# A change to a kernel

A Trainium2 kernel in raw Bass. Each change is traced through the code before it is run; then its result is given, and at the end why.

## The inputs

From the reference program:

~~~python
kernel_name = 'mk_seq_preln_d1_jaxref_r8_0b323a'
~~~

The reference program's inputs, by name, type and shape:

~~~text
L0_attn_x: float32 [16, 512, 128]
L0_attn_Wk: float32 [128, 128]
L0_attn_bk: float32 [128]
L0_attn_Wq: float32 [128, 128]
L0_attn_bq: float32 [128]
L0_attn_Wv: float32 [128, 128]
L0_attn_bv: float32 [128]
L0_attn_Wbeta: float32 [16, 128]
L0_attn_bbeta: float32 [16]
L0_attn_conv_k: float32 [128, 4]
L0_attn_conv_q: float32 [128, 4]
L0_attn_conv_v: float32 [128, 4]
L0_attn_rms_w: float32 [8]
L0_attn_Wout: float32 [128, 128]
L0_attn_bout: float32 [128]
L0_ffn_gate_w: float32 [8, 128]
L0_ffn_experts_gate_up: float32 [8, 352, 128]
L0_ffn_experts_down: float32 [8, 128, 176]
L0_ffn_shared_gate_w: float32 [352, 128]
L0_ffn_shared_up_w: float32 [352, 128]
L0_ffn_shared_down_w: float32 [128, 352]
L0_ffn_shared_expert_gate_w: float32 [1, 128]
~~~

## The kernel

This version passes the check below. Parts that the changes do not touch are left out, as marked.

~~~python
from contextlib import ExitStack
import numpy as np
import concourse.bass as bass
from concourse import mybir
F32 = mybir.dt.float32
ALU = mybir.AluOpType
ACT = mybir.ActivationFunctionType
AX = mybir.AxisListType
P = 128
B, L, D = 16, 512, 128
H, DH = 16, 8
GB = 4
CT = 32
SUB = 16
HALVES = CT // SUB
NJ = 4
TOK = NJ * CT
SEGS = L // TOK
STEPS = (B // GB) * SEGS
NCH = GB * TOK // SUB
TAPS = 4
E, I, SI = 8, 176, 352
IR = I - P
FB = E + E // 2 + 3
REST = (0, 64)
GCOLS = 480
SRC = SUB - 1
OFF = [NCH * sum(SRC - r for r in range(s)) for s in range(SRC + 1)]
NG = OFF[SRC] // GCOLS
EPS_LN, EPS_RMS, EPS_NORM = 1e-5, 1e-6, 1e-6
PRIMED = 48
CONSTS = dict(ident=P, blockones=P, repsel=GB * P, batchmask=GB, headmask=P, groupmask=P, diagmask=P, halfmask=HALVES,
              coef=SEGS * NJ * CT, tri_before=SEGS * NJ, neg_inv_tri=SEGS * NJ * CT)
WEIGHTS = dict(wproj=4 * P, bproj=4, convw=3 * TAPS, rmsw=1, wout=P, bout=P, gate=E + 1,
               gateup=FB * 2 * P, down=(2 * E + 3) * P)
def done(n):
    return n + (1 + PRIMED)
# ... lines 38 to 40 left out
    def at(self, a, k=0):
        return self.t * a + (a * self.c + k)
    def back(self, k):
        return Step(self.t, self.c - k)
FFN = [("x2T", 0, "act"), ("logits", 0, "dve")]
for _k in range(FB):
    FFN += [("gate", _k, "act"), ("up", _k, "dve")]
for _t in range(NJ):
    FFN += [("down", 3 * _t + _q, "dve") for _q in range(3)]
FFN_BANKS = 3
PREP = [("xT", "act"), ("k", "act"), ("q", "act"), ("v", "act"), ("beta", "act"), ("knorm", "act"), ("qnorm", "act")]
PREP += [(f"gram{r}", "act") for r in range(NG)]
def turn(items, q):
# ... lines 54 to 76 stand in the diff
def steps(eng, body):
    body(Step(0, 0), 0, interleave(True, False, False))
    body(Step(0, 1), 1, interleave(True, True, False))
    for s in range(2, SEGS):
        body(Step(0, s), s, interleave(True, True, True))
    with eng.Fori(SEGS, STEPS - 1, SEGS) as t:
        for s in range(SEGS):
            body(Step(t, s), s, interleave(True, True, True))
    body(Step(0, STEPS), 0, interleave(False, True, True))
    body(Step(0, STEPS + 1), 1, interleave(False, False, True))
def over(ap, axis, n):
    a = ap.unsqueeze(axis)
    shape = list(a.shape)
    shape[axis] = n
    return a.to_broadcast(shape)
def delta_rule_moe_block(nc, x, consts, weights, out):
    with ExitStack() as ctx:
# ... lines 94 to 117 left out
        wgu = cut(w_all, WEIGHTS, "gateup").rearrange("p (k x d) -> p k x d", k=FB, x=2)
        wdown = cut(w_all, WEIGHTS, "down").rearrange("p (k d) -> p k d", d=D)
# ... lines 120 to 122 left out
        xin = sb("xin", 2, NJ, D)
        xb = sb("xb", 2, NJ, D)
        stat = sb("stat", NJ, 6)
        mv = sb("mv", NJ, 2)
        rstd = sb("rstd", NJ)
        xn = sb("xn", NJ, D)
        xT = sb("xT", GB, TOK)
        pre = sb("pre", 3, GB, TAPS - 1 + TOK)
        cv = sb("cv", 3, GB, TOK)
        sq = sb("sq", 2, GB * TOK)
        beta = sb("beta", GB, TOK)
        K = sb("K", 2, GB, TOK)
        Q = sb("Q", 2, GB, TOK)
        X = sb("X", 2, 2, GB, TOK)
        G = sb("G", OFF[SRC])
        tmp = sb("tmp", 2, NCH, SRC)
# ... lines 139 to 154 left out
        osum = sb("osum", H)
        orms = sb("orms", H)
        on = sb("on", P)
        oT = sb("oT", P)
        x1 = sb("x1", 2, NJ, D)
        stat2 = sb("stat2", NJ, 6)
        mv2 = sb("mv2", NJ, 2)
        rstd2 = sb("rstd2", NJ)
        x2n = sb("x2n", NJ, D)
# ... lines 164 to 175 left out
        hid = sb("hid", FB, NJ * P)
# ... lines 177 to 182 left out
        def count(name, engine):
            counting[name] = (sem(name), engine)
            return counting[name][0]
        carried, var_ready, xn_ready, conv_done, units, solved = (
            count(n, "dve") for n in ("carried", "var_ready", "xn_ready", "conv_done", "units", "solved"))
        s_sb, w_sb, ux_sb, z_sb, o_summed, o_normed, x1_ready = (
            count(n, "dve") for n in ("s_sb", "w_sb", "ux_sb", "z_sb", "o_summed", "o_normed", "x1_ready"))
        var2_ready, x2n_ready, ffn_dve, logits_off, mix_ready = (
            count(n, "dve") for n in ("var2_ready", "x2n_ready", "ffn_dve", "logits_off", "mix_ready"))
# ... lines 192 to 199 stand in the diff
        d_prep, d_solve, d_rec, d_ffn, p_prep, p_ffn = (
            sem(n) for n in ("d_prep", "d_solve", "d_rec", "d_ffn", "p_prep", "p_ffn"))
        def prime(eng, who):
            for s, w in counting.values():
                if w == who:
                    eng.sem_inc(s, PRIMED)
        class Chain:
            def __init__(self, eng, s, each):
                self.eng, self.s, self.each, self.k = eng, s, each, 0
            def start(self, n, k=0):
                self.n, self.k = n, k
            def step(self, ins):
                ins.then_inc(self.s, 1)
                self.k += 1
                return self.k
            def wait(self, k=None):
                self.eng.wait_ge(self.s, self.n.at(self.each, self.k if k is None else k))
            def link(self, ins):
                self.step(ins)
                self.wait()
        def plain(eng):
            eng.sem_inc(passed, 1)
        block = ctx.enter_context(nc.Block())
        @block.sync
        def _(sp):
            for s in y_out:
                sp.sem_inc(s, 16)
            sp.dma_start(c_all[:, :], consts).then_inc(const_in, 16)
            sp.dma_start(xin[:, 0], x[0]).then_inc(x_in[0], 16)
            sp.dma_start(w_all[:, :], weights).then_inc(weight_in, 16)
            def load(n, u):
                sp.wait_ge(xn_ready, done(n.at(1, -2)))
                sp.wait_ge(xb_ready, done(n.at(1, -2)))
                sp.dma_start(xin[:, u], x[n.at(1)]).then_inc(x_in[u], 16)
            def store(n, u):
                sp.wait_ge(y_ready, done(n.at(NJ, NJ - 1)))
                sp.dma_start(out[n.at(1)], x1[:, u]).then_inc(y_out[u], 16)
# ... lines 237 to 246 left out
        def _(pe):
# ... lines 248 to 251 left out
            def prep(n, q):
# ... lines 253 to 257 left out
                if name == "xT":
                    pe.wait_ge(xn_ready, done(n.at(1)))
                    for j in range(NJ):
                        mm = pe.transpose(ps_prep[:, j * P:(j + 1) * P], xn[:, j, :], ident)
# ... lines 262 to 267 left out
                    mm = pe.matmul(ps_prep[:, :], blockones, sq[:, q - 5, :], start=True, stop=True)
                else:
                    r = q - 7
                    need = max(s for s in range(SRC) if OFF[s] < (r + 1) * GCOLS)
                    pe.wait_ge(gram_done, done(n.at(SRC, need)))
                    mm = pe.matmul(ps_prep[:, 0:GCOLS], blockones, G[:, r * GCOLS:(r + 1) * GCOLS], start=True, stop=True)
                mm.then_inc(prep_ps, 1)
            def keys(n, j):
                pe.wait_ge(u_sb, done(n.at(2 * NJ, 2 * j - 1)))
                pe.wait_ge(q_staged, done(n.at(NJ, j)))
                pe.transpose(ps_a[:, 0:P], KS[:, j % 2].rearrange("p b t -> p (b t)"), ident).then_inc(k_ps, 1)
            def scores(n, j):
                if j == 0:
                    pe.wait_ge(x1_ready, done(n.at(NJ, -1)))
                elif j == 1:
                    pe.wait_ge(s_sb, done(n.at(NJ, 0)))
                else:
                    pe.wait_ge(x1_ready, done(n.at(NJ, j - 2)))
                for b in range(GB):
                    mm = pe.matmul(ps_b[:, b * P:(b + 1) * P], KX[:, j % 2, b].rearrange("p h t -> p (h t)"),
                                   QX[:, j % 2, b].rearrange("p g t -> p (g t)"), start=True, stop=True)
                mm.then_inc(s_ps, 1)
            def new_values(n, s, j, h):
                c = 2 * j + h
                if h == 0:
                    pe.wait_ge(sx_staged, done(n.at(NJ, j)))
                    pe.wait_ge(kt_sb, done(n.at(NJ, j)))
                if c:
                    pe.wait_ge(w_sb, done(n.at(2 * NJ, c - 1)))
# ... lines 297 to 304 left out
            def add_states(bank, j, u, first):
                for g in range(4):
                    r = slice(32 * g, 32 * g + 32)
                    for b in range(GB):
                        mm = pe.matmul(bank[r, 32 * b:32 * b + 32], KTb[:, j % 2, b, r], u[:, r], start=first and b == 0,
                                       stop=False, skip_group_check=True)
                return mm
            def state(n, s, j, h):
                pe.wait_ge(u_sb, done(n.at(2 * NJ, 2 * j + h)))
                pe.wait_ge(k_spread, done(n.at(NJ, j)))
                if j == 0 and h == 0:
                    pe.wait_ge(w_sb, done(n.at(2 * NJ, -1)))
                add_states(ps_w, j, Uh[:, h, :], s == 0 and j == 0 and h == 0).then_inc(w_ps, 1)
            def replicate(n, j):
                pe.wait_ge(u_summed, done(n.at(2 * NJ, 2 * j)))
                if j < NJ - 1:
                    pe.wait_ge(s_sb, done(n.at(NJ, j + 1)))
                else:
                    pe.wait_ge(x1_ready, done(n.at(NJ, j - 1)))
                for b in range(GB):
                    mm = pe.matmul(ps_b[:, b * P:(b + 1) * P], repsel[:, b, :], UF[:, :], start=True, stop=True)
                mm.then_inc(rep_ps, 1)
            def outputs(n, s, j):
                pe.wait_ge(ux_sb, done(n.at(NJ, j)))
                pe.wait_ge(z_sb, done(n.at(NJ, j - 1)))
                fresh = s == 0 and j == 0
                for b in range(GB):
                    r = slice(CT * b, CT * (b + 1))
                    if not fresh:
                        pe.matmul(ps_b[r, 0:P], QS[:, j % 2, b, :], Wm[:, 2 * j % 4, b, :], start=True, stop=False,
                                  skip_group_check=True)
                        pe.matmul(ps_b[r, 0:P], QZ[:, j % 2, b, :], Zm[:, j % 2, b, :], start=False, stop=False,
                                  skip_group_check=True)
                    for g in range(4):
                        mm = pe.matmul(ps_b[r, 32 * g:32 * g + 32], ST[:, j % 2, b, g, :], UX[:, b, 32 * g:32 * g + 32],
                                       start=fresh and g == 0, stop=g == 3, skip_group_check=True)
                mm.then_inc(o_ps, 1)
            def average(n, s, j):
                pe.wait_ge(u_summed, done(n.at(2 * NJ, 2 * j + 1)))
# ... lines 344 to 348 left out
            def project_out(n, j):
                pe.wait_ge(oT_sb, done(n.at(NJ, j)))
                pe.matmul(ps_b[:, 0:P], oT[:, :], wout_s[:, :], start=True, stop=True).then_inc(xo_ps, 1)
            def ffn(n, q):
                name, k, _ = FFN[q]
                bank = ps_f[q % FFN_BANKS]
                if q >= FFN_BANKS:
                    p, m = q - FFN_BANKS, n
                else:
                    p, m = max(r for r in range(len(FFN)) if r % FFN_BANKS == q), n.back(1)
                who = FFN[p][-1]
                pe.wait_ge(ffn_act if who == "act" else ffn_dve, done(m.at(per(FFN, who), turn(FFN, p))))
                if name == "x2T":
                    pe.wait_ge(x2n_ready, done(n.at(1)))
                    for j in range(NJ):
                        mm = pe.transpose(bank[:, j * P:(j + 1) * P], x2n[:, j, :], ident)
                elif name == "logits":
                    pe.wait_ge(ffn_act, done(n.at(per(FFN, "act"), 0)))
                    for j in range(NJ):
                        mm = pe.matmul(bank[:, j * 16:j * 16 + E + 1], x2T[:, j * P:(j + 1) * P], wgate, start=True, stop=True)
                elif name in ("gate", "up"):
                    mm = pe.matmul(bank[:, :], wgu[:, k, name == "up", :], x2T[:, :], start=True, stop=True)
                else:
                    j, part = k // 3, k % 3
                    pe.wait_ge(ffn_dve, done(n.at(per(FFN, "dve"), FB)))
                    cols = slice(j * P, (j + 1) * P)
                    if part < 2:
                        for e in range(4 * part, 4 * part + 4):
                            o = bank[:, (e % 4) * D:(e % 4 + 1) * D]
# ... lines 378 to 380 left out
                    else:
                        for s in range(3):
                            mm = pe.matmul(bank[:, 0:D], hid[:, FB - 3 + s, cols], wdown[:, 2 * E + s, :], start=s == 0, stop=s == 2)
                mm.then_inc(ffn_ps, 1)
            def body(n, s, items):
                rec, f, u, rs = n.back(1), n.back(2), s % 2, (s - 1) % SEGS
                for item in items:
                    kind, j = item[0], item[1]
                    if kind == "prep":
                        prep(n, j)
                    elif kind == "keys":
                        keys(rec, j)
                    elif kind == "S":
                        scores(rec, j)
                    elif kind == "u":
                        new_values(rec, rs, j, item[2])
                    elif kind == "w":
                        state(rec, rs, j, item[2])
                    elif kind == "rep":
                        replicate(rec, j)
                    elif kind == "O":
                        outputs(rec, rs, j)
                    elif kind == "Z":
                        average(rec, rs, j)
                    elif kind == "oT":
                        turn_o(rec, j)
                    elif kind == "xout":
                        project_out(rec, j)
                    elif kind == "ffn":
                        ffn(f, j)
            steps(pe, body)
        @block.scalar
        def _(act):
# ... lines 414 to 418 left out
            def prep(n, q):
                name = PREP[q][0]
                act.wait_ge(prep_ps, done(n.at(len(PREP), q)))
                if name == "xT":
                    ins = act.activation(xT[:, :, :].rearrange("p b (j t) -> p j b t", j=NJ),
                                         ps_prep[:, :].rearrange("p (j b t) -> p j b t", j=NJ, b=GB), ACT.Copy)
                elif q < 4:
                    if q == 1:
                        act.wait_ge(carried, done(n.at(1)))
# ... lines 428 to 434 stand in the diff
                    ins = act.activation(sq[:, q - 5, :], ps_prep[:, :], ACT.Sqrt)
                else:
                    r = q - 7
                    ins = act.copy(G[:, r * GCOLS:(r + 1) * GCOLS], ps_prep[:, 0:GCOLS])
                ins.then_inc(prep_act, 1)
            def root(n, ready_, std, made):
                act.wait_ge(ready_, done(n.at(1)))
                act.activation(std[:, :], std[:, :], ACT.Sqrt, bias=eps[:, 0:1]).then_inc(made, 1)
            def shapes(n):
                act.wait_ge(conv_done, done(n.at(1)))
                act.wait_ge(prep_ps, done(n.at(len(PREP), -NG - 1)))
                for x_ in range(2):
                    act.activation(sq[:, x_, :], cv[:, x_].rearrange("p b t -> p (b t)"), ACT.Square).then_inc(squares, 1)
                act.activation(cv[:, 2], cv[:, 2], ACT.Silu).then_inc(v_silu, 1)
            def stage(n, u, j):
                act.wait_ge(solved, done(n.at(1)))
                act.wait_ge(u_ps, done(n.at(2 * NJ, 2 * (j - 2) + 1)))
                t = slice(CT * j, CT * (j + 1))
                act.copy(SX[:, j % 2, 0], X[:, u, 0, :, t])
                act.mul(SX[:, j % 2, 1], X[:, u, 1, :, t], -1.0).then_inc(sx_staged, 1)
            def keys(n, j):
                act.wait_ge(k_ps, done(n.at(NJ, j)))
                act.wait_ge(k_spread, done(n.at(NJ, j - 1)))
                act.copy(KT[:, :], ps_a[:, 0:P]).then_inc(kt_sb, 1)
            def new_values(n, j, h):
                act.wait_ge(u_ps, done(n.at(2 * NJ, 2 * j + h)))
                act.wait_ge(w_ps, done(n.at(2 * NJ, 2 * (j - 1) + h)))
                act.wait_ge(u_summed, done(n.at(2 * NJ, 2 * (j - 1))))
                act.activation(Uh[:, h, :], ps_a[:, 0:P], ACT.Copy, scale=halfmask[:, h:h + 1]).then_inc(u_sb, 1)
            def outputs(n, j):
# ... lines 465 to 470 stand in the diff
                act.wait_ge(oT_ps, done(n.at(NJ, j)))
                act.wait_ge(xo_ps, done(n.at(NJ, j - 1)))
                act.copy(oT[:, :], ps_b[:, 0:P]).then_inc(oT_sb, 1)
            def ffn(n, q):
                name, k, who = FFN[q]
                bank = ps_f[q % FFN_BANKS]
                if name == "logits":
                    act.wait_ge(logits_off, done(n.at(1)))
# ... lines 479 to 482 left out
                act.wait_ge(ffn_ps, done(n.at(len(FFN), q)))
                if name == "x2T":
                    act.copy(x2T[:, :], bank[:, :]).then_inc(ffn_act, 1)
                else:
                    act.wait_ge(ffn_dve, done(n.at(per(FFN, "dve"), 1 + k - 2)))
                    act.activation(silu[:, k % 2, :], bank[:, :], ACT.Silu).then_inc(ffn_act, 1)
            def body(n, s, items):
                rec, f, u, rs = n.back(1), n.back(2), s % 2, (s - 1) % SEGS
                for item in items:
                    kind, j = item[0], item[1]
                    if kind == "ln1":
                        root(n, var_ready, rstd, std_ready)
                    elif kind == "ln2":
                        root(f, var2_ready, rstd2, std2_ready)
                    elif kind == "prep":
                        prep(n, j)
                    elif kind == "conv":
                        shapes(n)
                    elif kind == "stage":
                        stage(rec, 1 - u, j)
                    elif kind == "keys":
                        keys(rec, j)
                    elif kind == "u":
# ... lines 506 to 511 stand in the diff
                        ffn(f, j)
            steps(act, body)
        @block.vector
        def _(dve):
            prime(dve, "dve")
            dve.memset(eps[:, 0:1], EPS_LN)
            dve.memset(eps[:, 1:2], EPS_RMS)
            dve.memset(pre[:, :, :, :], 0.0)
# ... lines 520 to 524 left out
            dve.tensor_scalar(wout_s[:, :], wout, rmsw, None, ALU.mult).then_inc(ready, 1)
            dve.wait_ge(ready, 2)
            prep_chain = Chain(dve, d_prep, 3 + 9 + 4)
            solve_chain = Chain(dve, d_solve, 2 * SRC - 1)
            rec_chain = Chain(dve, d_rec, NJ)
            ffn_chain = Chain(dve, d_ffn, 3 + 7)
            def carry(n, s):
                dve.wait_ge(conv_done, done(n.at(1, -1)))
                if s == 0:
# ... lines 534 to 540 stand in the diff
                plain(dve)
                for j in range(NJ):
# ... lines 543 to 548 stand in the diff
                    ins = dve.tensor_scalar(dst[:, j, :], src[:, j, :], mv_[:, j, 0:1], rstd_[:, j:j + 1],
                                            ALU.subtract, ALU.mult)
# ... lines 551 to 561 stand in the diff
                    for x_ in range(3):
                        taps = pre[:, x_, :, j:j + TOK]
                        w = convw[:, x_, j:j + 1]
                        if j == 0:
                            ins = dve.tensor_scalar(cv[:, x_], taps, w, None, ALU.mult)
                        else:
                            prep_chain.wait(3 + 3 * (j - 1) + x_ + 1)
                            ins = dve.scalar_tensor_tensor(out=cv[:, x_], in0=taps, scalar=w, in1=cv[:, x_], op0=ALU.mult, op1=ALU.add)
                        if j < TAPS - 1:
                            prep_chain.step(ins)
                ins.then_inc(conv_done, 1)
            def unit(n, u, x_):
                dve.wait_ge(prep_act, done(n.at(len(PREP), 5 + x_)))
                dst = (K, Q)[x_]
                dve.wait_ge(q_staged, done(n.at(NJ, -NJ - 1)))
                prep_chain.start(n, 12 + 2 * x_)
                prep_chain.link(dve.tensor_scalar(sq[:, x_, :], sq[:, x_, :], EPS_NORM, None, ALU.add))
# ... lines 579 to 596 stand in the diff
                dve.wait_ge(s_ps, done(n.at(NJ, j)))
                dve.wait_ge(o_ps, done(n.at(NJ, j - 2)))
                dve.tensor_tensor(ST[:, j % 2].rearrange("p b g t -> p (b g) t"), ps_b[:, :].rearrange("p (a t) -> p a t", t=CT),
                                  over(coef[:, NJ * s + j, :], 1, GB * 4),
                                  ALU.mult).then_inc(s_sb, 1)
            def by_head(dst, bank):
                return dve.tensor_tensor(dst.rearrange("p b (g d) -> p b g d", g=4),
                                         over(bank[:, 0:GB * 32].rearrange("p (b d) -> p b d", b=GB), 2, 4),
                                         over(blockones.rearrange("p (g d) -> p g d", g=4), 1, GB), ALU.mult)
            def state(n, j, h):
                c = 2 * j + h
                dve.wait_ge(o_ps, done(n.at(NJ, j - 1)))
                dve.wait_ge(w_ps, done(n.at(2 * NJ, c)))
                by_head(Wm[:, (c + 1) % 4], ps_w).then_inc(w_sb, 1)
            def replicate(n, j):
                dve.wait_ge(rep_ps, done(n.at(NJ, j)))
                dve.wait_ge(o_ps, done(n.at(NJ, j - 1)))
                dve.tensor_tensor(UX[:, :, :], ps_b[:, :].rearrange("p (b d) -> p b d", b=GB), over(diagmask, 1, GB),
                                  ALU.mult).then_inc(ux_sb, 1)
# ... lines 616 to 624 stand in the diff
                dve.wait_ge(oT_ps, done(n.at(NJ, j - 1)))
                dve.tensor_tensor(on[:, :].rearrange("p (h i) -> p h i", i=DH), ps_b[:, 0:P].rearrange("p (h i) -> p h i", i=DH),
                                  over(orms[:, :], 2, DH), ALU.mult).then_inc(o_normed, 1)
            def residual(n, u, j):
                dve.wait_ge(xo_ps, done(n.at(NJ, j)))
                dve.wait_ge(xb_ready, done(n.at(1)))
                if j == 0:
                    dve.wait_ge(y_out[u], half(n, u, 16))
# ... lines 633 to 648 stand in the diff
                ffn_chain.link(dve.tensor_tensor(score[:, :, 0:E], lexp[:, :, :], over(lsum[:, :], 2, E), ALU.mult))
                plain(dve)
                for j in range(NJ):
                    ins = dve.max(top[:, j, :], score[:, j, 0:E])
                ffn_chain.link(ins)
                ffn_chain.link(dve.tensor_copy(want[:, :, 0:2], top[:, :, 0:2]))
                plain(dve)
                for j in range(NJ):
                    ins = dve.match_replace(left[:, j, :], want[:, j, :], score[:, j, :], 0.0)
                ffn_chain.link(ins)
                dve.tensor_tensor(mixw[:, :, 0:E], score[:, :, 0:E], left[:, :, 0:E], ALU.subtract)
                dve.wait_ge(exp_done, done(n.at(2, 1)))
                dve.tensor_scalar(mixw[:, :, E], share[:, :], 0.5, 0.5, ALU.mult, ALU.add).then_inc(mix_ready, 1)
            def ffn(n, q):
                name, k, who = FFN[q]
                bank = ps_f[q % FFN_BANKS]
                if who != "dve":
# ... lines 666 to 672 stand in the diff
                else:
                    j, part = k // 3, k % 3
                    if k == 0:
                        dve.wait_ge(mix_ready, done(n.at(1)))
                    dve.wait_ge(y_ready, done(n.at(NJ, j - 2)))
                    if part < 2:
                        e = slice(4 * part, 4 * part + 4)
                        dve.tensor_tensor(wsum[:, j % 2, e, :], bank[:, :].rearrange("p (e d) -> p e d", d=D),
                                          over(mixw[:, j, e], 2, D), ALU.mult).then_inc(ffn_dve, 1)
                    else:
                        dve.tensor_scalar(wsum[:, j % 2, E, :], bank[:, 0:D], mixw[:, j, E:E + 1], None, ALU.mult).then_inc(ffn_dve, 1)
            def body(n, s, items):
                rec, f, u, rs = n.back(1), n.back(2), s % 2, (s - 1) % SEGS
                for item in items:
                    kind, j = item[0], item[1]
                    if kind == "carry":
# ... lines 689 to 700 stand in the diff
                        state(rec, j, item[2])
                    elif kind == "rep":
# ... lines 703 to 714 stand in the diff
        @block.gpsimd
        def _(pool):
# ... lines 717 to 723 stand in the diff
                pool.wait_ge(x1_ready, done(n.at(NJ, -NJ - 1)))
                pool.tensor_tensor(xb[:, u], xin[:, u], over(bout, 1, NJ), ALU.add).then_inc(xb_ready, 1)
            def mix(n, u):
                pool.wait_ge(prep_act, done(n.at(len(PREP), 4)))
                pool.wait_ge(v_silu, done(n.at(1)))
                pool.wait_ge(units, done(n.at(2, 1)))
                pool.wait_ge(sx_staged, done(n.at(NJ, -NJ - 1)))
                prep_chain.start(n)
# ... lines 732 to 748 stand in the diff
                t = slice(CT * j, CT * (j + 1))
                s = j % 2
                plain(pool)
                pool.tensor_copy(KS[:, s], K[:, u, :, t])
                for b in range(GB):
                    pool.tensor_tensor(KX[:, s, b], over(K[:, u, b, t], 1, 4), headmask.rearrange("p (h t) -> p h t", t=CT), ALU.mult)
                    pool.tensor_tensor(QX[:, s, b], over(Q[:, u, b, t], 1, 4), groupmask.rearrange("p (h t) -> p h t", t=CT), ALU.mult)
                pool.tensor_copy(QS[:, s], Q[:, u, :, t])
                pool.tensor_tensor(QZ[:, s], Q[:, u, :, t], over(neg_inv_tri[:, NJ * rs + j, :], 1, GB), ALU.mult).then_inc(q_staged, 1)
            def spread(n, j):
                pool.wait_ge(z_ps, done(n.at(NJ, j - 2)))
                pool.wait_ge(kt_sb, done(n.at(NJ, j)))
                pool.tensor_tensor(KTb[:, j % 2], over(KT[:, :], 1, GB), over(batchmask, 2, P), ALU.mult).then_inc(k_spread, 1)
            def usum(n, s, j):
# ... lines 763 to 765 left out
                pool.tensor_tensor(UF[:, :], Uh[:, 0, :], Uh[:, 1, :], ALU.add).then_inc(u_summed, 1)
                pool.wait_ge(u_summed, done(n.at(2 * NJ, 2 * j)))
                pool.tensor_tensor(UZ[:, :], UF[:, :], tri_before[:, NJ * s + j:NJ * s + j + 1].to_broadcast([P, P]), ALU.mult).then_inc(u_summed, 1)
            def combine(n, u, j):
                pool.wait_ge(ffn_dve, done(n.at(per(FFN, "dve"), 1 + FB + 3 * j + 2)))
                w = wsum[:, j % 2]
                ffn_chain.start(n, 4 * j)
                ffn_chain.link(pool.tensor_tensor(w[:, 0:4, :], w[:, 0:4, :], w[:, 4:8, :], ALU.add))
                ffn_chain.link(pool.tensor_tensor(w[:, 0:2, :], w[:, 0:2, :], w[:, 2:4, :], ALU.add))
                ffn_chain.step(pool.tensor_tensor(w[:, 0, :], w[:, 0, :], w[:, 1, :], ALU.add))
                ffn_chain.link(pool.tensor_tensor(w[:, E, :], w[:, E, :], x1[:, u, j, :], ALU.add))
                pool.tensor_tensor(x1[:, u, j, :], w[:, 0, :], w[:, E, :], ALU.add).then_inc(y_ready, 1)
            def body(n, s, items):
                rec, f, u, rs = n.back(1), n.back(2), s % 2, (s - 1) % SEGS
                for item in items:
                    kind, j = item[0], item[1]
                    if kind == "ln1":
# ... lines 783 to 788 stand in the diff
                        spread(rec, j)
                    elif kind == "usum":
                        usum(rec, rs, j)
                    elif kind == "ffn" and FFN[j][0] == "down" and FFN[j][1] % 3 == 2:
                        combine(f, u, FFN[j][1] // 3)
            steps(pool, body)
def half(n, u, k):
    return n.at(8, k - 8 * u)
def constants():
    p, c = np.arange(P)[:, None], np.arange(P)[None, :]
    tri = lambda n: n * (n + 1) / 2.0
    first = CT * np.arange(SEGS * NJ)
    s, t = p[:, :, None] % CT, np.arange(CT)[None, None, :]
    f = first[None, :, None]
    parts = dict(
# ... lines 804 to 812 left out
        tri_before=tri(first[None, :] + p % CT),
# ... lines 814 to 816 left out
def kernel(**inputs):
    import concourse.bacc as _bacc
    from concourse.bass_utils import run_bass_kernel_spmd as _run
    a = {k: np.asarray(v) for k, v in inputs.items()}
    rep = lambda v: np.repeat(v, DH, axis=0)
    gu = np.zeros((D, FB, 2, P), np.float32)
# ... lines 823 to 831 left out
    for s in range(3):
        m = min(P, SI - P * s)
        for z, w in enumerate((a["L0_ffn_shared_gate_w"], a["L0_ffn_shared_up_w"])):
            gu[:, FB - 3 + s, z, :m] = w[P * s:P * s + m].T
        dn[:m, 2 * E + s] = a["L0_ffn_shared_down_w"][:, P * s:P * s + m].T
    parts = dict(
        wproj=np.concatenate([a["L0_attn_Wk"].T, a["L0_attn_Wq"].T, a["L0_attn_Wv"].T, rep(a["L0_attn_Wbeta"]).T], axis=1),
        bproj=np.stack([a["L0_attn_bk"], a["L0_attn_bq"], a["L0_attn_bv"], rep(a["L0_attn_bbeta"])], axis=1),
# ... lines 840 to 845 left out
        down=dn.reshape(P, -1),
# ... lines 847 to 852 left out
    args = [nc.dram_tensor(k, v.shape, F32, kind="ExternalInput").ap() for k, v in arrays.items()]
    args.append(nc.dram_tensor("out_y", (STEPS, P, NJ, D), F32, kind="ExternalOutput").ap())
# ... lines 855 to 858 left out
~~~

## The check

Each version is built for the chip and then run in the instruction-level simulator with its race detector on. The run must end, and the outputs must be finite and agree with the reference within bounds. A version can fail by a data race, a semaphore race, a deadlock, NaN or inf, wrong values, a read of memory that it has not written, or a refusal by the build. The simulator fills memory that was never written with NaN and refuses most reads of bytes that still belong to an earlier tile.

## Change 1, to the kernel above

~~~diff
--- before.py
+++ after.py
@@ -54,23 +54,32 @@
     return sum(x[-1] == items[q][-1] for x in items[:q])
 def per(items, who):
     return sum(x[-1] == who for x in items)
-def spaced(first, last, items):
+def spaced(kind, items):
+    first, last = PLACES[kind]
     return [(first + (last - first) * k / max(1, len(items) - 1), x) for k, x in enumerate(items)]
+PLACES = dict(ln1=(0.0, 0.0), xn1=(0.02, 0.02), project=(0.04, 0.13), conv=(0.135, 0.135), norms=(0.25, 0.27), mix=(0.275, 0.275),
+              cross=(0.28, 0.4), sums=(0.32, 0.5), solve=(0.5, 0.9),
+              ln2=(0.0, 0.0), xn2=(0.015, 0.015), head=(0.02, 0.03), route=(0.06, 0.06), hidden=(0.04, 0.6), down=(0.61, 0.99))
+CHUNK_START, CHUNK_LENGTH = 0.0, 0.2
+BEHIND = dict(stage=0.0, keys=0.02, S=0.04, u0=0.05, w0=0.08, u1=0.10, usum=0.12, w1=0.13, rep=0.14, Z=0.16, O=0.18, osum=0.2,
+              onorm=0.22, oT=0.23, xout=0.25)
 def prep_thread():
-    return (spaced(0.0, 0.01, [("carry", 0), ("ln1", 0)]) + spaced(0.04, 0.13, [("prep", q) for q in range(5)])
-            + [(0.135, ("conv", 0))] + spaced(0.25, 0.27, [("prep", 5), ("prep", 6)]) + [(0.275, ("mix", 0))]
-            + spaced(0.42, 0.56, [("prep", q) for q in range(7, 7 + NG)]) + spaced(0.57, 0.97, [("solve", s) for s in range(SRC)]))
+    return (spaced("ln1", [("carry", 0), ("ln1", 0)]) + spaced("xn1", [("xn1", 0)])
+            + spaced("project", [("prep", q) for q in range(5)]) + spaced("conv", [("conv", 0)])
+            + spaced("norms", [("prep", 5), ("prep", 6)]) + spaced("mix", [("mix", 0)])
+            + spaced("cross", [("cross", s) for s in range(SRC)]) + spaced("sums", [("prep", q) for q in range(7, 7 + NG)])
+            + spaced("solve", [("solve", s) for s in range(2 * SRC)]))
 def rec_thread():
-    out = [("stage", 0), ("keys", 0), ("S", 0)]
+    out = []
     for j in range(NJ):
-        last = [(x, j - 1) for x in ("rep", "O", "Z", "oT", "xout")] if j else [None] * 5
-        nxt = [(x, j + 1) for x in ("stage", "keys", "S")] if j < NJ - 1 else [None] * 3
-        out += [("u", j, 0), last[0], ("w", j, 0), last[1], last[2], nxt[0], ("u", j, 1), ("usum", j), last[3], ("w", j, 1),
-                last[4], nxt[1], nxt[2]]
-    out += [(x, NJ - 1) for x in ("rep", "O", "Z", "oT", "xout")]
-    return spaced(0.005, 0.995, [x for x in out if x])
+        for kind, place in BEHIND.items():
+            item = (kind[0], j, int(kind[1])) if kind in ("u0", "u1", "w0", "w1") else (kind, j)
+            out.append((CHUNK_START + CHUNK_LENGTH * j + place, item))
+    return out
 def ffn_thread():
-    return spaced(0.0, 0.99, [("ln2", 0)] + [("ffn", q) for q in range(len(FFN))])
+    q = [("ffn", q) for q in range(len(FFN))]
+    return (spaced("ln2", [("ln2", 0)]) + spaced("xn2", [("xn2", 0)]) + spaced("head", q[:2]) + spaced("route", [("route", 0)])
+            + spaced("hidden", q[2:2 + 2 * FB]) + spaced("down", q[2 + 2 * FB:]))
 def interleave(prep, rec, ffn):
     threads = [f() for on, f in ((rec, rec_thread), (ffn, ffn_thread), (prep, prep_thread)) if on]
     return [x for _, x in sorted((y for t in threads for y in t), key=lambda y: y[0])]
@@ -192,8 +201,8 @@
         prep_act, squares, v_silu, sx_staged, kt_sb, u_sb, o_squared, o_root, oT_sb = (
             count(n, "act") for n in ("prep_act", "squares", "v_silu", "sx_staged", "kt_sb", "u_sb", "o_squared", "o_root", "oT_sb"))
         ffn_act, exp_done, std_ready, std2_ready = (count(n, "act") for n in ("ffn_act", "exp_done", "std_ready", "std2_ready"))
-        xb_ready, mixed, gram_done, q_staged, k_spread, u_summed, y_ready = (
-            count(n, "pool") for n in ("xb_ready", "mixed", "gram_done", "q_staged", "k_spread", "u_summed", "y_ready"))
+        xb_ready, gram_done, q_staged, k_spread, u_summed, y_ready = (
+            count(n, "pool") for n in ("xb_ready", "gram_done", "q_staged", "k_spread", "u_summed", "y_ready"))
         prep_ps, k_ps, u_ps, s_ps, w_ps, rep_ps, o_ps, z_ps, oT_ps, xo_ps, ffn_ps = (
             count(n, "pe") for n in ("prep_ps", "k_ps", "u_ps", "s_ps", "w_ps", "rep_ps", "o_ps", "z_ps",
                                      "oT_ps", "xo_ps", "ffn_ps"))
@@ -428,7 +437,7 @@
                     ins = act.activation(pre[:, q - 1, :, TAPS - 1:], ps_prep[:, :].rearrange("p (b t) -> p b t", b=GB),
                                          ACT.Identity, bias=bproj[:, q - 1:q])
                 elif name == "beta":
-                    act.wait_ge(mixed, done(n.at(1, -1)))
+                    act.wait_ge(gram_done, done(n.at(SRC, -1)))
                     ins = act.activation(beta[:, :, :].rearrange("p b t -> p (b t)"), ps_prep[:, :], ACT.Tanh,
                                          bias=half_bbeta[:, :], scale=0.5)
                 elif q < 7:
@@ -465,6 +474,7 @@
                 act.wait_ge(o_ps, done(n.at(NJ, j)))
                 act.wait_ge(o_normed, done(n.at(NJ, j - 1)))
                 act.activation(osq[:, :], ps_b[:, 0:P], ACT.Square).then_inc(o_squared, 1)
+            def root_o(n, j):
                 act.wait_ge(o_summed, done(n.at(NJ, j)))
                 act.activation(orms[:, :], osum[:, :], ACT.Sqrt, scale=1.0 / DH, bias=eps[:, 1:2]).then_inc(o_root, 1)
             def turn_o(n, j):
@@ -506,6 +516,8 @@
                         new_values(rec, j, item[2])
                     elif kind == "O":
                         outputs(rec, j)
+                    elif kind == "osum":
+                        root_o(rec, j)
                     elif kind == "oT":
                         turn_o(rec, j)
                     elif kind == "ffn":
@@ -534,7 +546,7 @@
                     dve.memset(pre[:, :, :, 0:TAPS - 1], 0.0).then_inc(carried, 1)
                 else:
                     dve.tensor_copy(pre[:, :, :, 0:TAPS - 1], pre[:, :, :, TOK:]).then_inc(carried, 1)
-            def layernorm(n, chain, stat_, mv_, rstd_, asked, given, src, dst):
+            def moments(chain, stat_, mv_, rstd_, asked, src):
                 for j in range(NJ):
                     ins = dve.bn_stats(stat_[:, j, :], src[:, j, :])
                 chain.link(ins)
@@ -543,6 +555,7 @@
                     ins = dve.bn_aggr(mv_[:, j, :], stat_[:, j, :])
                 chain.link(ins)
                 dve.tensor_copy(rstd_[:, :], mv_[:, :, 1]).then_inc(asked, 1)
+            def normalize(n, chain, mv_, rstd_, given, src, dst):
                 dve.wait_ge(given, done(n.at(1)))
                 chain.link(dve.reciprocal(rstd_[:, :], rstd_[:, :]))
                 for j in range(NJ):
@@ -551,11 +564,14 @@
                 return ins
             def ln1(n, u):
                 dve.wait_ge(x_in[u], half(n, u, 16))
+                prep_chain.start(n)
+                moments(prep_chain, stat, mv, rstd, var_ready, xin[:, u])
+            def xn1(n, u):
                 dve.wait_ge(prep_ps, done(n.at(len(PREP), -len(PREP))))
-                prep_chain.start(n)
-                layernorm(n, prep_chain, stat, mv, rstd, var_ready, std_ready, xin[:, u], xn).then_inc(xn_ready, 1)
+                prep_chain.start(n, 2)
+                normalize(n, prep_chain, mv, rstd, std_ready, xin[:, u], xn).then_inc(xn_ready, 1)
             def conv(n):
-                dve.wait_ge(mixed, done(n.at(1, -1)))
+                dve.wait_ge(gram_done, done(n.at(SRC, -1)))
                 dve.wait_ge(prep_act, done(n.at(len(PREP), 3)))
                 prep_chain.start(n, 3)
                 for j in range(TAPS):
@@ -579,18 +595,22 @@
                 prep_chain.link(dve.reciprocal(sq[:, x_, :], sq[:, x_, :]))
                 dve.tensor_tensor(dst[:, u].rearrange("p b t -> p (b t)"), sq[:, x_, :],
                                   cv[:, x_].rearrange("p b t -> p (b t)"), ALU.mult).then_inc(units, 1)
-            def solve(n, u, s):
-                if s == 0:
+            def solve(n, u, s, part):
+                if s == 0 and part == 0:
                     dve.wait_ge(prep_act, done(n.at(len(PREP), len(PREP) - 1)))
-                    dve.wait_ge(mixed, done(n.at(1)))
-                    solve_chain.start(n)
+                    dve.wait_ge(gram_done, done(n.at(SRC, SRC - 1)))
                 m = SRC - s
                 Ts = G[:, OFF[s]:OFF[s] + NCH * m].rearrange("p (c t) -> p c t", c=NCH)
                 Xu = X[:, u].rearrange("p x b (c t) -> p x (b c) t", t=SUB)
-                solve_chain.link(dve.tensor_tensor(tmp[:, :, :, 0:m], over(Ts, 1, 2), over(Xu[:, :, :, s], 3, m), ALU.mult))
+                solve_chain.start(n, 2 * s + part)
+                if s or part:
+                    solve_chain.wait()
+                if part == 0:
+                    solve_chain.step(dve.tensor_tensor(tmp[:, :, :, 0:m], over(Ts, 1, 2), over(Xu[:, :, :, s], 3, m), ALU.mult))
+                    return
                 ins = dve.tensor_tensor(Xu[:, :, :, s + 1:], Xu[:, :, :, s + 1:], tmp[:, :, :, 0:m], ALU.subtract)
                 if s < SRC - 1:
-                    solve_chain.link(ins)
+                    solve_chain.step(ins)
                 else:
                     ins.then_inc(solved, 1)
             def scores(n, s, j):
@@ -616,9 +636,10 @@
             def average(n, j):
                 dve.wait_ge(z_ps, done(n.at(NJ, j)))
                 by_head(Zm[:, (j + 1) % 2], ps_z).then_inc(z_sb, 1)
-            def outputs(n, j):
+            def sum_squares(n, j):
                 dve.wait_ge(o_squared, done(n.at(NJ, j)))
                 dve.tensor_reduce(osum[:, :], osq[:, :].rearrange("p (h i) -> p h i", i=DH), AX.X, ALU.add).then_inc(o_summed, 1)
+            def normalize_o(n, j):
                 dve.wait_ge(o_root, done(n.at(NJ, j)))
                 rec_chain.start(n, j)
                 rec_chain.link(dve.reciprocal(orms[:, :], orms[:, :]))
@@ -633,16 +654,21 @@
                 dve.tensor_tensor(x1[:, u, j, :], ps_b[:, 0:P], xb[:, u, j, :], ALU.add).then_inc(x1_ready, 1)
             def ln2(n, u):
                 dve.wait_ge(x1_ready, done(n.at(NJ, NJ - 1)))
+                ffn_chain.start(n)
+                moments(ffn_chain, stat2, mv2, rstd2, var2_ready, x1[:, u])
+            def xn2(n, u):
                 dve.wait_ge(ffn_ps, done(n.at(len(FFN), -len(FFN))))
-                ffn_chain.start(n)
-                layernorm(n, ffn_chain, stat2, mv2, rstd2, var2_ready, std2_ready, x1[:, u], x2n).then_inc(x2n_ready, 1)
-            def route(n, bank):
+                ffn_chain.start(n, 2)
+                normalize(n, ffn_chain, mv2, rstd2, std2_ready, x1[:, u], x2n).then_inc(x2n_ready, 1)
+            def less_maximum(n, bank):
                 ffn_chain.start(n, 3)
                 dve.wait_ge(exp_done, done(n.at(2, -1)))
                 dve.tensor_copy(lg[:, :, 0:E + 1], bank[:, 0:NJ * 16].rearrange("p (j e) -> p j e", e=16)[:, :, 0:E + 1]).then_inc(ffn_dve, 1)
                 dve.wait_ge(ffn_dve, done(n.at(per(FFN, "dve"), 0)))
                 ffn_chain.link(dve.tensor_reduce(lmax[:, :], lg[:, :, 0:E], AX.X, ALU.max))
                 dve.tensor_tensor(lexp[:, :, :], lg[:, :, 0:E], over(lmax[:, :], 2, E), ALU.subtract).then_inc(logits_off, 1)
+            def route(n):
+                ffn_chain.start(n, 4)
                 dve.wait_ge(exp_done, done(n.at(2, 0)))
                 ffn_chain.link(dve.tensor_reduce(lsum[:, :], lexp[:, :, :], AX.X, ALU.add))
                 ffn_chain.link(dve.reciprocal(lsum[:, :], lsum[:, :]))
@@ -666,7 +692,7 @@
                     return
                 dve.wait_ge(ffn_ps, done(n.at(len(FFN), q)))
                 if name == "logits":
-                    route(n, bank)
+                    less_maximum(n, bank)
                 elif name == "up":
                     dve.wait_ge(ffn_act, done(n.at(per(FFN, "act"), 1 + k)))
                     dve.tensor_tensor(hid[:, k, :], silu[:, k % 2, :], bank[:, :], ALU.mult).then_inc(ffn_dve, 1)
@@ -689,12 +715,14 @@
                         carry(n, s)
                     elif kind == "ln1":
                         ln1(n, u)
+                    elif kind == "xn1":
+                        xn1(n, u)
                     elif kind == "conv":
                         conv(n)
                     elif kind == "prep" and j in (5, 6):
                         unit(n, u, j - 5)
                     elif kind == "solve":
-                        solve(n, u, j)
+                        solve(n, u, j // 2, j % 2)
                     elif kind == "S":
                         scores(rec, rs, j)
                     elif kind == "w":
@@ -703,12 +731,18 @@
                         replicate(rec, j)
                     elif kind == "Z":
                         average(rec, j)
-                    elif kind == "O":
-                        outputs(rec, j)
+                    elif kind == "osum":
+                        sum_squares(rec, j)
+                    elif kind == "onorm":
+                        normalize_o(rec, j)
                     elif kind == "xout":
                         residual(rec, 1 - u, j)
                     elif kind == "ln2":
                         ln2(f, u)
+                    elif kind == "xn2":
+                        xn2(f, u)
+                    elif kind == "route":
+                        route(f)
                     elif kind == "ffn":
                         ffn(f, j)
             steps(dve, body)
@@ -717,7 +751,7 @@
             prime(pool, "pool")
             pool.wait_ge(const_in, 16)
             pool.wait_ge(weight_in, 16)
-            prep_chain = Chain(pool, p_prep, 2)
+            prep_chain = Chain(pool, p_prep, 3)
             ffn_chain = Chain(pool, p_ffn, 4 * NJ)
             def bias(n, u):
                 pool.wait_ge(x_in[u], half(n, u, 16))
@@ -732,17 +766,17 @@
                 plain(pool)
                 prep_chain.link(pool.tensor_scalar(beta[:, :, :], beta[:, :, :], 0.5, 0.5, ALU.mult, ALU.add))
                 prep_chain.link(pool.tensor_tensor(X[:, u, 1], K[:, u], beta[:, :, :], ALU.mult))
-                pool.tensor_tensor(X[:, u, 0], cv[:, 2], beta[:, :, :], ALU.mult)
-                pool.wait_ge(solved, done(n.at(1, -1)))
+                prep_chain.step(pool.tensor_tensor(X[:, u, 0], cv[:, 2], beta[:, :, :], ALU.mult))
+            def cross(n, u, s):
+                if s == 0:
+                    pool.wait_ge(solved, done(n.at(1, -1)))
+                    prep_chain.start(n, 3)
+                    prep_chain.wait()
                 Kc = K[:, u].rearrange("p b (c t) -> p (b c) t", t=SUB)
                 Bc = X[:, u, 1].rearrange("p b (c t) -> p (b c) t", t=SUB)
-                for s in range(SRC):
-                    m = SRC - s
-                    ins = pool.tensor_tensor(G[:, OFF[s]:OFF[s] + NCH * m].rearrange("p (c t) -> p c t", c=NCH),
-                                             Bc[:, :, s + 1:], over(Kc[:, :, s], 2, m), ALU.mult)
-                    ins.then_inc(gram_done, 1)
-                pool.wait_ge(gram_done, done(n.at(SRC, SRC - 1)))
-                pool.sem_inc(mixed, 1)
+                m = SRC - s
+                pool.tensor_tensor(G[:, OFF[s]:OFF[s] + NCH * m].rearrange("p (c t) -> p c t", c=NCH),
+                                   Bc[:, :, s + 1:], over(Kc[:, :, s], 2, m), ALU.mult).then_inc(gram_done, 1)
             def stage(n, u, rs, j):
                 pool.wait_ge(o_ps, done(n.at(NJ, j - 2)))
                 pool.wait_ge(k_ps, done(n.at(NJ, j - 2)))
@@ -783,6 +817,8 @@
                         bias(n, u)
                     elif kind == "mix":
                         mix(n, u)
+                    elif kind == "cross":
+                        cross(n, u, j)
                     elif kind == "stage":
                         stage(rec, 1 - u, rs, j)
                     elif kind == "keys":
~~~

### Trace

1. The hunks, in order.
- Schedule: `spaced` takes a kind looked up in `PLACES`. `rec_thread` becomes four chunks of length 0.2, with each item's offset taken from `BEHIND`. New items are `xn1`, `cross`, `osum`, `onorm`, `xn2` and `route`, and solve now has 30 items.
- Semaphores: `mixed` is removed.
- Scalar: the beta wait moves from `mixed` to `gram_done`; `outputs` is split into `outputs` and `root_o`, with a matching dispatch entry.
- Vector: `layernorm` is split into `moments` and `normalize` (stat, mv, rstd, xn, x2n). The conv wait moves to `gram_done`. `solve` is split in parts (tmp, X, d_solve). `outputs` is split (osum, orms, on), and so is `route` (lg, lexp, d_ffn). Dispatch entries follow.
- Pool: `p_prep` goes from 2 to 3 per step; `mix` loses the G loop, which becomes `cross`. A dispatch entry is added.
- Tensor and sync: no hunk. The offset is +9 at old line 192 and still +9 at old line 428, so nothing between them changed in length, and no hunk lies between them.

2. Do the new waits on `gram_done` replace `mixed`? `cross` increments it 15 times per step. The solve wait `done(n.at(SRC, SRC - 1))` is 15n+14+49 = 15n+63, which is all 15 increments above the 48 primed. The conv and beta waits, `done(n.at(SRC, -1))`, are 15n+48: the primed value at n=0, and every cross of step n-1 later on. Cross s=0 waits `solved` of n-1 and `p_prep` at 3n+3, and the last of those three is the X[:,u,0] product. So a full `gram_done` also covers mix's reads of cv and beta and its writes of X. The replacement holds.

3. Is the d_solve arithmetic right? Each step has 2*15-1 = 29. Item 0 (s=0, part 0) waits nothing on the chain and steps to 1. Item 1 waits 29n+1 and steps to 2. Item 15 (s=7, part 1) waits 29n+15. Item 28 waits 29n+28 and steps to 29; item 29 waits 29n+29 and increments `solved`. tmp is reused across steps only after cross has waited `solved` of n-1. The counts agree.

4. Can the Gram sums overtake the cross items in the queues? OFF begins 0, 480, 928, 1344. Sum r=0 needs s=0, placed at 0.28 against 0.32. Sum r=1 needs s=2, at about 0.297 against 0.346. Sum r=7 needs s=14, at 0.4 against 0.5. Every wait looks backwards in item order, so this part cannot block.

5. The layernorm split: `moments` links k=1 and 2, then asks the scalar engine; `normalize` starts at k=2, waits `given`, and links k=3. conv starts at k=3 against 3 + 9 + 4 = 16 per step. On the scalar engine `root` sits in the ln1 item, before xn1. ffn_chain likewise runs 2, 3, then 4 after `lmax`, then route from 4 up to 10. Clean.

6. The recurrent order needs placing with real numbers. For j=0: stage 0.00, keys 0.02, S 0.04, u0 0.05, w0 0.08, u1 0.10, usum 0.12, w1 0.13, rep 0.14, Z 0.16, O 0.18, osum 0.20, onorm 0.22, oT 0.23, xout 0.25. For j=1: stage 0.20, keys 0.22, S 0.24, u0 near 0.25. Hence ("rep", 0) at 0.14 comes before ("S", 1) at 0.24 on every engine, since `interleave` sorts one list for all of them.

The old order was different: for j=0 it emitted u, w, stage1, u, usum, w, keys1, S1, and only then, inside j=1, rep0. S(j+1) used to come before rep(j).

7. Which waits depended on that old order? All of S, rep, O, oT and xout write ps_b. The tensor engine's `replicate` reads:
`if j < NJ - 1: pe.wait_ge(s_sb, done(n.at(NJ, j + 1)))`.
No hunk touches it. At the first recurrent body, `body(Step(0, 1), 1, ...)`, rec is Step(0, 0). With j=0 the wait is for done(1) = 1+49 = 50.

Who increments `s_sb`? Only the vector `scores`, with `.then_inc(s_sb, 1)`, once per S item, after `dve.wait_ge(s_ps, done(n.at(NJ, j)))`. Priming gives 48 and S(0) gives 49. The fiftieth needs vector scores(1), hence `s_ps` from tensor `scores` j=1. That instruction lies behind rep(0) in the tensor queue.

8. Could anything free it? The wait belongs to the tensor engine's own instruction stream, so its later matmuls do not go past it. `scores` j=1 would itself wait `s_sb` at 49, which is met, but it is never reached. The vector queue has its own ("rep", 0), which waits `rep_ps` at 49; that comes from the blocked replicate, and vector scores(1) is later still. Both queues therefore stand before the instructions that would release them. The circle does not depend on timing or data. Does execution reach it? u0(0), u1(0) and w(0) refer to chunk 0 or primed counts, and `replicate` waits `u_summed` for usum at 0.12, which is earlier.

9. Other order-sensitive waits of chunk 0. `scores` for j=2 waits x1_ready of j=0, with xout(0) at 0.25 against S(2) at 0.44: backwards. rep(3) waits x1_ready of chunk 2, xout(2) at 0.65 against rep(3) at 0.74: backwards. S(1) at 0.24 would be placed before xout(0) at 0.25 and wait only `s_sb` of chunk 0, while oT(0)'s result in ps_b may still be unread by `turn_o`. That would be an overlap hazard on ps_b, but it sits behind the blocked rep(0) and is never issued.

10. Could a race show up before the stop? Step 0 runs preparation only, and steps 2 to 5 closed its changed accesses. Up to rep(0), the recurrent items use chunk 0 and the bodies that existed before. The pool usum lines and several tensor prep lines are left out and cannot be checked. A leftover use of `mixed` in them would be a build error, but nothing printed shows one.

11. Weighing: the stop at tensor rep(0) in body 1, waiting for `s_sb` 50 when only 49 can come, is certain on every schedule and is met first. The ps_b hazard of step 9 lies behind it. The forecast is a deadlock.

Verdict before the run: it deadlocks (chance of passing: 2 in 100).

### Result

The version deadlocked.

~~~text
DeadlockException: Deadlock detected!
simulate(): machine quiescent with 22 timeline(s) still parked — deadlock:
  Core 0: PE waits for DVE, DVE waits for PE.
  The program has branches, so an instruction said to be still to come may never run.
  Core 0: PE is stuck at I-245 (Matmult, kernel.py:334): s_sb (Sem115) is 49 and must be >= 50. DVE I-8244 (TensorTensor, kernel.py:619) would add 1, but comes 8 instructions after I-8231, where DVE is stuck; 30 more instructions would add to it.
  Core 0: DVE is stuck at I-8231 (EventSemaphore, just before kernel.py:634): rep_ps (Sem151) is 48 and must be >= 49. PE I-248 (Matmult, kernel.py:334) would add 1, but comes 3 instructions after I-245, where PE is stuck; 31 more instructions would add to it.
  Core 0: SP is stuck at I-13409 (FusedRegOps, just before kernel.py:245): y_ready (Sem145) is 48 and must be >= 52. PL I-12101 (TensorTensor, kernel.py:811) would add 1, but comes 151 instructions after I-11897, where PL is stuck; 31 more instructions would add to it.
  Core 0: ACT is stuck at I-6131 (Event
~~~

## Trying a fix

Steps 7 and 8 found this fault: PE in `replicate` needs `s_sb` 50 with 49 present, and DVE waits for `rep_ps` 49 with 48 present. Step 9 names the `ps_b` overlap behind it. The waits must follow S, rep, O, oT, next S, xout; Z before O likewise needs its own `z_sb` wait.

~~~diff
--- before.py
+++ after.py
@@ -289,8 +289,6 @@
                 if j == 0:
                     pe.wait_ge(x1_ready, done(n.at(NJ, -1)))
-                elif j == 1:
-                    pe.wait_ge(s_sb, done(n.at(NJ, 0)))
-                else:
-                    pe.wait_ge(x1_ready, done(n.at(NJ, j - 2)))
+                else:
+                    pe.wait_ge(oT_sb, done(n.at(NJ, j - 1)))
                 for b in range(GB):
                     mm = pe.matmul(ps_b[:, b * P:(b + 1) * P], KX[:, j % 2, b].rearrange("p h t -> p (h t)"),
@@ -327,8 +325,6 @@
             def replicate(n, j):
                 pe.wait_ge(u_summed, done(n.at(2 * NJ, 2 * j)))
-                if j < NJ - 1:
-                    pe.wait_ge(s_sb, done(n.at(NJ, j + 1)))
-                else:
-                    pe.wait_ge(x1_ready, done(n.at(NJ, j - 1)))
+                pe.wait_ge(s_sb, done(n.at(NJ, j)))
+                pe.wait_ge(x1_ready, done(n.at(NJ, j - 1)))
                 for b in range(GB):
                     mm = pe.matmul(ps_b[:, b * P:(b + 1) * P], repsel[:, b, :], UF[:, :], start=True, stop=True)
@@ -350,4 +346,5 @@
                 mm.then_inc(o_ps, 1)
             def average(n, s, j):
+                pe.wait_ge(z_sb, done(n.at(NJ, j - 1)))
                 pe.wait_ge(u_summed, done(n.at(2 * NJ, 2 * j + 1)))
                 pe.wait_ge(z_sb, done(n.at(NJ, j - 1)))
@@ -357,4 +354,6 @@
                 pe.transpose(ps_b[:, 0:P], on[:, :], ident).then_inc(oT_ps, 1)
             def project_out(n, j):
+                if j < NJ - 1:
+                    pe.wait_ge(s_sb, done(n.at(NJ, j + 1)))
                 pe.wait_ge(oT_sb, done(n.at(NJ, j)))
                 pe.matmul(ps_b[:, 0:P], oT[:, :], wout_s[:, :], start=True, stop=True).then_inc(xo_ps, 1)
~~~

`replicate` now waits for its own scores and the previous residual. The next `scores` waits until `oT_sb` shows `ps_b` was read, and `project_out` waits for those scores. Every such wait looks backwards in the new order. The added `z_sb` wait protects `ps_z`, because Z now precedes O. The left-out lines of `turn_o`, `usum` and `new_values` could still hide an assumption about the old order, but the printed counts close without a circle. Chance of passing: 84 in 100.

The patched version passed the check.

The run confirms that the rewritten waits break the circle; the patched version was not run on a chip. The patch cures the fault and keeps the new places. S, rep, O, oT and xout all use the first columns of `ps_b`, so the rewritten waits forbid overlaps that would clash there. The try is wrong that Z needs an added `z_sb` wait and that this wait protects `ps_z`: the unchanged last line of that hunk shows that `average` already held the same wait, so the added line changes nothing. No run tested any of the four hunks alone.

## Why change 1 failed

An in-order stream cannot wait for an increment that depends on its own later instructions; the code and the message bear this out. Before the change, `rec_thread` issued S of chunk j+1 ahead of rep of chunk j, so the wait for `s_sb` of `j + 1` looked backwards and also kept rep from overwriting unread scores in `ps_b`.

A chip would hang too: the Trainium skill's page "Debugging Trainium Hangs" names unsatisfiable semaphore waits as a cause.

The trace in hindsight. The forecast of a deadlock was right. Steps 6 to 8 decided it, and they hold: the order of places, the wait in `replicate`, and the vector queue held before its own later scores.

Step 9's second hazard follows from the printed waits: S of chunk 1 waited only for the scores of chunk 0, so nothing printed kept it from overwriting `ps_b` before `turn_o` had read it. The failing run stopped before reaching it. In the patched version `scores` waits for `oT_sb` of chunk j-1.

Step 10 left usum and some tensor prep lines open. The program was built, which settles the doubt about a leftover `mixed`, and the patched version passed with those lines as they were.

To carry over. When a change reorders the items that every engine walks, recheck each unchanged wait, above all one that names a later chunk (here `j + 1`): the chain of waits behind its increment must not lead back to an instruction that comes after the wait in its own queue. Recheck also the waits that guard a shared PSUM bank, and rewrite those that no longer fit the order of its users.
